# A change to a kernel

A Trainium2 kernel in raw Bass. Each change is traced through the code before it is run; then its result is given, and at the end why.

## The inputs

From the reference program:

~~~python
kernel_name = 'mk_xattn_ffn_d1_seqx_r2_e8ff2b'
~~~

The reference program's inputs, by name, type and shape:

~~~text
x: float32 [2, 2048, 512]
ctx_768: float32 [2, 77, 384]
L0_xattn_Wq: float32 [512, 1024]
L0_xattn_Wk: float32 [384, 1024]
L0_xattn_Wv: float32 [384, 1024]
L0_xattn_Wout: float32 [1024, 512]
L0_xattn_bout: float32 [512]
L0_ffn_W_r: float32 [512, 512]
L0_ffn_W_k: float32 [512, 512]
L0_ffn_W_v: float32 [512, 512]
L0_ffn_mu_r: float32 [512]
L0_ffn_mu_k: float32 [512]
~~~

## The kernel

This version passes the check below. Parts that the changes do not touch are left out, as marked.

~~~python
from contextlib import ExitStack
import concourse.bass as bass
from concourse import mybir
F32 = mybir.dt.float32
F32R = mybir.dt.float32r
ALU = mybir.AluOpType
ACT = mybir.ActivationFunctionType
X = mybir.AxisListType.X
P = 128
Q = 32
HEADS = 8
STRETCH = 1.5
EPS = 1e-5
BANK = 512
def xattn_ffn(nc, x, ctx_768, Wq, Wk, Wv, Wout, bout, W_r, W_k, W_v, mu_r, mu_k, out):
    batches, seq, D = x.shape
    C = ctx_768.shape[2]
    J = ctx_768.shape[0] * ctx_768.shape[1]
    inner = Wq.shape[1]
    DH = inner // HEADS
    assert DH == P and D == 4 * P and C % P == 0 and P < J < 2 * P
    DC = D // P
    CC = C // P
    TILES = batches * seq // P
    GROUP = 4
    GROUPS = TILES // GROUP
    GROUPS_PER_BATCH = seq // P // GROUP
    HPB = BANK // J
    HEAD_BANKS = [(b, min(b + HPB, HEADS)) for b in range(0, HEADS, HPB)]
    assert len(HEAD_BANKS) == 3 and GROUPS_PER_BATCH == 4
    SCALE = float(DH) ** -0.5
    HJ = HEADS * J
    QK = 2 * J
    FULL = QK // Q
    REST = QK - FULL * Q
    BLOCKS = FULL + 2
    WIDE = BLOCKS * Q
# ... lines 38 to 40 left out
    HIGH_ROWS = ONE1 + 1 - (FULL + 1) * Q
    SPLIT = J // Q
    FIRST = J - SPLIT * Q
    assert 0 < FIRST < Q and Q - REST < REST
    P_GROUPS = [(0, 4), (4, 8), (8, BLOCKS)]
    EARLY = HEAD_BANKS[1][1]
# ... lines 47 to 50 left out
    x_dram = nc.dram_tensor("x_rows", (TILES * P, D), F32, kind="Internal").ap()
    p_dram = nc.dram_tensor("prob_rows", (TILES * P, 4 * WIDE), F32, kind="Internal").ap()
    act_dram = nc.dram_tensor("square_rows", (TILES * P, D), F32, kind="Internal").ap()
    x2_dram = nc.dram_tensor("x2_rows", (TILES * P, D), F32, kind="Internal").ap()
    with ExitStack() as stack:
        base = -(-nc.sbuf_base // 64) * 64
        cursor = [base]
        def size_of(shape):
            n = 4
            for s in shape[1:]:
                n *= s
            return -(-n // 32) * 32
        def sb(name, shape, dt=F32, at=None):
            offset = cursor[0] if at is None else at
            if at is None:
                cursor[0] += size_of(shape)
            assert offset + size_of(shape) <= nc.sbuf_top, (name, offset, size_of(shape), nc.sbuf_top)
            return nc.alloc_sbuf_tensor_at(name, shape, dt, offset=offset)
# ... lines 69 to 167 left out
        def bank(name):
            return stack.enter_context(nc.psum_tensor(name, [P, BANK], F32))
        S = [bank(f"scores{i}") for i in range(3)]
        T = [bank(f"ffn{i}") for i in range(3)]
        O = bank("attended")
        XB = bank("spare")
        def sem(name):
            return stack.enter_context(nc.semaphore(name))
# ... lines 176 to 218 left out
        mixed_split = {w: sem(f"x{w}_split") for w in "kr"}
        halo_zeroed, halo_kept, halo_ready = sem("halo_zeroed"), sem("halo_kept"), sem("halo_ready")
        k_done, relu_ready, square_ready = sem("k_done"), sem("relu_ready"), sem("square_ready")
        act_stored, act_landed, act_turned, act_hi_ready, act_split = (
# ... lines 223 to 225 left out
        r_done, gate_ready, kv_done, gated, out_ready = (
            sem("r_done"), sem("gate_ready"), sem("kv_done"), sem("gated"), sem("out_ready"))
        def begun(n):
            return not isinstance(n, int) or n >= 0
        def is_tile(t):
            return not isinstance(t, int) or 0 <= t < TILES
        def turned_by_pe(t):
            return isinstance(t, int) and t < 2
        def is_last(t):
            return isinstance(t, int) and t == TILES - 1
        def place(g, s):
            return 4 * g + s
        def comes_in_steps(t):
            return is_tile(t) and not (isinstance(t, int) and t < 6)
        def turns(eng, step):
            with eng.Fori(1, GROUPS - 1) as g:
                for s in range(GROUP):
                    step(g, s)
            for s in range(GROUP):
                step(GROUPS - 1, s)
            step(GROUPS, 0)
        def x_view(rows):
            return rows[:].rearrange("p (c k) -> p c k", k=P)
        def in_quarters(rows):
            return rows[:].rearrange("p (c q i) -> p c q i", q=4, i=Q)
        def by_quarter(rows):
            return rows[:].rearrange("p (q c i) -> p c q i", q=4, i=Q)
        def head_columns(h):
            return h // 2, slice((h % 2) * J, (h % 2 + 1) * J)
        def score_banks(t):
            return T if isinstance(t, int) and t == 1 else S
        WQ_BANKS = T + [XB]
        A_BANKS = [S, T]
        V_BANKS = [XB, T[0], T[1]]
        B_BANKS = [S[0], S[1], S[2], XB]
        LAST_BANKS = [XB, S[2]]
        block = stack.enter_context(nc.Block())
        @block.sync
        def _(sp):
            wq_rows = Wq.rearrange("(c p) n -> p c n", p=P)
            def load_rows(dst, src, loaded):
                sp.dma_start(dst[:], src.rearrange("(c p) n -> p c n", p=P)).then_inc(loaded, 16)
            def load_x_in(i):
                sp.dma_start(x_in[i][:], xt[i * P:(i + 1) * P, :]).then_inc(x_loaded[i], 16)
# ... lines 270 to 280 left out
            def load_quarters(w, src):
                rows = src.rearrange("(b i) (q k) -> q i b k", i=Q, q=4)
                for q in range(4):
                    sp.dma_start(raw_w[w][q * Q:(q + 1) * Q, :, :], rows[q]).then_inc(ffn_loaded[w], 16)
# ... lines 285 to 289 left out
            def load_bias():
                sp.wait_ge(bias_cleared, 1)
                bias = bout.rearrange("(a d) -> a d", a=1)
                for row in (ONE1 % Q, ONE2 % Q):
                    sp.dma_start(bias_rows[row:row + 1, :], bias).then_inc(bias_loaded, 16)
            def store_x(t):
                sp.wait_ge(xn_ready, t + 1)
                sp.dma_start(x_dram[bass.ds(t * P, P), :], normed[:]).then_inc(xn_stored, 16)
            def hand(to, dram, t, landed):
                rows = dram[bass.ds(t * P, P), :].rearrange("(r i) (q k) -> q i r k", i=Q, q=4)
                for q in range(4):
                    sp.dma_start(to[q * Q:(q + 1) * Q, :].rearrange("i (r k) -> i r k", r=4), rows[q]
                                 ).then_inc(landed, 16)
            def hand_x(t):
                sp.wait_ge(xn_stored, 16 * (t - 1))
                if begun(t - 3):
                    sp.wait_ge(x_turned, t)
                hand(handed, x_dram, t, xn_handed)
            def store_probs(t, slot):
                sp.wait_ge(probs_ready, t + 1)
                sp.dma_start(p_dram[bass.ds(t * P, P), :], probs[slot][:].rearrange("p q k -> p (q k)")
                             ).then_inc(probs_stored, 16)
            def hand_probs(t):
                sp.wait_ge(probs_stored, 16 * (t + 1))
                sp.nop(nofuse=True)
                if begun(t - 1):
                    sp.wait_ge(probs_turned, t)
                rows = p_dram[bass.ds(t * P, P), :].rearrange("(r i) (q k) -> q i r k", i=Q, q=4)
                for q in range(4):
                    sp.dma_start(probs_handed[q * Q:(q + 1) * Q, :, :], rows[q]).then_inc(probs_landed, 16)
            def store_x2(t):
                sp.wait_ge(xn2_ready, t + 1)
                sp.dma_start(x2_dram[bass.ds(t * P, P), :], normed2[:]).then_inc(xn2_stored, 16)
            def hand_x2(t):
                sp.wait_ge(xn2_stored, 16 * (t + 1))
                if begun(t - 1):
                    sp.wait_ge(xn2T_ready, t)
                hand(handed2, x2_dram, t, xn2_handed)
            def store_squares(t):
                sp.wait_ge(square_ready, t + 1)
                sp.dma_start(act_dram[bass.ds(t * P, P), :], act[:]).then_inc(act_stored, 16)
            def hand_squares(t):
                sp.wait_ge(act_stored, 16 * (t + 1))
                if begun(t - 1):
                    sp.wait_ge(act_turned, t)
                hand(act_handed, act_dram, t, act_landed)
            def load_x(t, slot):
                sp.wait_ge(x2_ready, t - 3)
                sp.dma_start(x_in[slot][:], xt[bass.ds(t * P, P), :]).then_inc(x_loaded[slot], 16)
            def store(t, slot):
                sp.wait_ge(out_ready, t + 1)
                sp.dma_start(yt[bass.ds(t * P, P), :], x2[slot][:]).then_inc(stored[slot], 16)
            def store_last():
                rows = yt[(TILES - 1) * P:TILES * P, :]
                for i in range(2):
                    cols = slice(i * D // 2, (i + 1) * D // 2)
                    sp.wait_ge(last_ready, i + 1)
                    sp.dma_start(rows[:, cols], x2[3][:, cols]).then_inc(stored[3], 16)
            def step(g, s):
                t = place(g, s)
                if comes_in_steps(t + 3):
                    store_x(t + 3)
                store(t - 3, (s + 1) % 4)
                if comes_in_steps(t + 3):
                    hand_x(t + 3)
                if is_tile(t + 1):
                    hand_probs(t + 1)
                if is_tile(t + 2):
                    store_probs(t + 2, s % 2)
                if is_tile(t + 4):
                    load_x(t + 4, s)
                if is_tile(t) and not is_last(t):
                    store_x2(t)
                if is_tile(t - 1) and not is_last(t - 1):
                    store_squares(t - 1)
                if is_tile(t) and not is_last(t):
                    hand_x2(t)
                if is_tile(t - 1) and not is_last(t - 1):
                    hand_squares(t - 1)
            load_bias()
            store_x(2)
            hand_x(2)
            sp.wait_ge(consts_ready, 1)
            store_probs(0, 0)
            sp.dma_start(x_early[0][:], xt[4 * P:5 * P, :]).then_inc(early_loaded[0], 16)
            with nc.allow_non_contiguous_dma(reason="two vectors of 512 as columns"):
                for w, src in (("k", mu_k), ("r", mu_r)):
                    for q in range(4):
                        part = src[q * P:(q + 1) * P].rearrange("(k i) -> i k", i=Q)
                        sp.dma_start(mu[w][q * Q:(q + 1) * Q, :], part).then_inc(mu_loaded, 16)
            sp.dma_start(x_early[1][:], xt[5 * P:6 * P, :]).then_inc(early_loaded[1], 16)
            store_x(3)
            hand_probs(0)
            hand_x(3)
            store_probs(1, 1)
            store_x(4)
            hand_probs(1)
            hand_x(4)
            store_probs(2, 0)
            store_x2(0)
            hand_probs(2)
            hand_x2(0)
            store_x(5)
            load_x(4, 0)
            hand_x(5)
            store_probs(3, 1)
            load_x(5, 1)
            store_x2(1)
            hand_x2(1)
            hand_probs(3)
            load_x(6, 2)
            store_squares(0)
            store_x2(2)
            hand_squares(0)
            hand_x2(2)
            store_probs(4, 0)
            store_x(6)
            hand_x(6)
            hand_probs(4)
            store_squares(1)
            hand_squares(1)
            store_probs(5, 1)
            load_x(7, 3)
            store_x2(3)
            store(0, 0)
            hand_x2(3)
            store_squares(2)
            hand_squares(2)
            turns(sp, step)
            store(TILES - 2, 2)
            store_last()
            for i in range(4):
                sp.wait_ge(stored[i], 16 * (GROUPS + i // 3))
        @block.tensor
        def _(te):
            def three_passes(psum, left, right, first, last):
                te.matmul(psum, left[0], right[0], start=first, stop=False)
                te.matmul(psum, left[0], right[1], start=False, stop=False)
                return te.matmul(psum, left[1], right[0], start=False, stop=last)
            def turn_x(t):
                te.wait_ge(xn_ready, t + 1)
                if begun(t - 1):
                    te.wait_ge(xT_ready, t)
                rows = normed2 if t else normed
                for c in range(DC):
                    last = te.transpose(O[:, c * P:(c + 1) * P], rows[:, c * P:(c + 1) * P], identity[:])
                last.then_inc(x_turned, 1)
            def scores(t):
                te.wait_ge(xT_ready, t + 1)
                hi, lo = x1T if isinstance(t, int) and t == 1 else (xT_hi, xT_lo)
                banks = score_banks(t)
                for b, (h0, h1) in enumerate(HEAD_BANKS):
                    if isinstance(t, int) and t == 1:
                        te.wait_ge(A_ready, 3 * DC)
                        te.wait_ge(vT_ready, 3)
                    elif isinstance(t, int) and t == 2:
                        if b == 0:
                            te.wait_ge(B_ready, FULL)
                        elif b == 1:
                            te.wait_ge(packed_ready, 1)
                        else:
                            te.wait_ge(packed_rows_ready, 1)
                    elif begun(t - 1):
                        te.wait_ge(exp_done, 3 * t + b - 2)
                    n0, n1 = h0 * J, h1 * J
                    for c in range(DC):
                        last = three_passes(banks[b][:, 0:n1 - n0], (hi[:, c, :], lo[:, c, :]),
                                            (A_hi[:, c, n0:n1], A_lo[:, c, n0:n1]), c == 0, c == DC - 1)
                    last.then_inc(scores_done, 1)
            def attend(t):
                if begun(t - 1):
                    te.wait_ge(x2_ready, t)
                for g, (c0, c1) in enumerate(P_GROUPS):
# ... lines 463 to 473 left out
            def ffn_rows(bank, parts, weights, meanwhile=None):
                for c in range(DC):
                    rows = tuple(p[:, c, :] for p in parts)
                    last = three_passes(bank[:], rows, tuple(w[:, c, :] for w in weights), c == 0, c == DC - 1)
                    if c == 0 and meanwhile:
                        meanwhile()
                return last
            def key_rows(t):
                if begun(t - 1):
                    te.wait_ge(relu_ready, t)
                else:
                    te.wait_ge(W_ready, DC)
                te.wait_ge(mixed_split["k"], t + 1)
                ffn_rows(T[1], (mixed_hi["k"], mixed_lo["k"]), WT["k"]).then_inc(k_done, 1)
            def gate_rows(t, meanwhile=None):
                if begun(t - 1):
                    te.wait_ge(gate_ready, t)
                else:
                    te.wait_ge(W_ready, 2 * DC)
                te.wait_ge(mixed_split["r"], t + 1)
                ffn_rows(T[0], (mixed_hi["r"], mixed_lo["r"]), WT["r"], meanwhile).then_inc(r_done, 1)
            def value_rows(t):
                if begun(t - 1):
                    te.wait_ge(gated, t)
                else:
                    te.wait_ge(W_ready, 3 * DC)
                te.wait_ge(act_split, t + 1)
                ffn_rows(T[2], (act_hi, act_lo), WT["v"]).then_inc(kv_done, 1)
            def turn_last_x2():
                te.wait_ge(xn2_ready, TILES)
                te.wait_ge(exp_done, 3 * TILES)
                for c in range(DC):
                    last = te.transpose(S[0][:, c * P:(c + 1) * P], normed2[:, c * P:(c + 1) * P], identity[:])
                last.then_inc(last_turned, 1)
            def turn_last_squares():
                te.wait_ge(square_ready, TILES)
                for c in range(DC):
                    last = te.transpose(S[1][:, c * P:(c + 1) * P], normed[:, c * P:(c + 1) * P], identity[:])
                last.then_inc(act_turned, 1)
            def last_value_rows():
                last_hi, last_lo = mixed_hi["k"], mixed_lo["k"]
                te.wait_ge(act_split, TILES)
                for i, bank in enumerate(LAST_BANKS):
                    cols = slice(i * D // 2, (i + 1) * D // 2)
                    for c in range(DC):
                        last = three_passes(bank[:, 0:D // 2], (last_hi[:, c, :], last_lo[:, c, :]),
                                            tuple(w[:, c, cols] for w in WT["v"]), c == 0, c == DC - 1)
                    last.then_inc(last_done, 1)
            def step(g, s):
# ... lines 523 to 525 left out
                if is_tile(t):
                    attend(t)
                if is_last(t):
                    value_rows(t - 3)
                key_rows(t - 1)
                gate_rows(t - 1, turn_last_x2 if is_last(t) else None)
                if is_last(t - 1):
                    turn_last_squares()
                if not is_last(t + 1):
                    value_rows(t - 2)
                if is_last(t - 1):
                    last_value_rows()
            def values_out(c):
# ... lines 539 to 559 left out
            def keep_busy(n):
                for _ in range(n):
                    te.matmul(T[0][:, 0:P], normed[:, 0:P], normed[:, 0:P], start=True, stop=True)
# ... lines 563 to 645 left out
        def _(act_e):
            copy = nc.scalar.copy
            def x_norm(t, slot):
                act_e.wait_ge(shift1_ready, t + 1)
                if begun(t - 3):
                    act_e.wait_ge(xn_stored, 16 * (t - 2))
                elif begun(t - 2):
                    act_e.wait_ge(x_turned, 1)
                to = x_view((normed, normed2)[t]) if turned_by_pe(t) else by_quarter(normed)
                rows = x_in[slot] if slot is not None else x_early[t - 4]
                rows = x_view(rows) if turned_by_pe(t) else in_quarters(rows)
                nc.scalar.activation(to, rows, ACT.Identity, bias=shift1[:], scale=rstd1[:]).then_inc(xn_ready, 1)
            def x2_norm(t, slot):
                act_e.wait_ge(shift2_ready, t + 1)
                if begun(t - 1):
                    act_e.wait_ge(xn2_stored, 16 * t)
                else:
                    act_e.wait_ge(x_turned, 2)
                to = in_quarters(normed2) if is_last(t) else normed2[:]
                rows = by_quarter(x2[slot]) if is_last(t) else x2[slot][:]
                nc.scalar.activation(to, rows, ACT.Identity, bias=shift2[:], scale=rstd2[:]).then_inc(xn2_ready, 1)
            def x_hi(t):
                act_e.wait_ge(x_turned, t + 1)
                if begun(t - 2):
                    act_e.wait_ge(scores_done, 3 * t)
                copy((x1T[0] if isinstance(t, int) and t == 1 else xT_hi)[:], x_view(O) if turned_by_pe(t) else xT[:]).then_inc(xT_hi_ready, 1)
            def exponentials(t, slot, b):
                h0, h1 = HEAD_BANKS[b]
                if b == 0:
                    if begun(t - 2):
                        act_e.wait_ge(probs_stored, 16 * (t - 1))
                act_e.wait_ge(max_ready, 3 * t + b + 1)
                for h in range(h0, h1):
                    q, cols = head_columns(h)
                    last = nc.scalar.activation(probs[slot][:, q, cols], score_banks(t)[b][:, (h - h0) * J:(h - h0 + 1) * J],
                                                ACT.Exp, bias=neg_max[:, h:h + 1], accum_out=row_sum[:, h:h + 1])
                last.then_inc(exp_done, 1)
            def normalise_early(t, slot):
                act_e.wait_ge(inv_ready, 2 * t + 1)
                for h in range(EARLY):
                    q, cols = head_columns(h)
                    last = nc.scalar.mul(probs[slot][:, q, cols], probs[slot][:, q, cols], inv_sum[:, h:h + 1])
                last.then_inc(normalised_early, 1)
            def pack_hi(t, slot):
                act_e.wait_ge(normalised_early, t + 1)
                act_e.wait_ge(normalised_late, t + 1)
                rest = probs[slot][:, :, FULL * Q:QK]
                copy(probs_high[slot][:, :, HIGH1:HIGH1 + REST], rest)
                copy(probs_high[slot][:, :, HIGH2:HIGH2 + REST], rest).then_inc(high_ready, 1)
            def probs_hi(t, g):
                c0, c1 = P_GROUPS[g]
                if g == 0:
                    act_e.wait_ge(probs_turned, t + 1)
                    if begun(t - 1):
                        act_e.wait_ge(attended, t)
                copy(pT_hi[:, c0:c1, :], pT[:, c0:c1, :]).then_inc(pT_hi_ready, 1)
            def mixed_high(w, t):
                act_e.wait_ge(mixed_ready[w], t + 1)
                copy(mixed_hi[w][:], mixed[w][:]).then_inc(mixed_hi_ready[w], 1)
            def squares_hi(t):
                act_e.wait_ge(act_turned, t + 1)
                if is_last(t):
                    copy(mixed_hi["k"][:], x_view(S[1])).then_inc(act_hi_ready, 1)
                    return
                if begun(t - 1):
                    act_e.wait_ge(kv_done, t)
                copy(act_hi[:], actT[:]).then_inc(act_hi_ready, 1)
            def squares(t):
                act_e.wait_ge(k_done, t + 1)
                if is_last(t):
                    act_e.wait_ge(xn_stored, 16 * (TILES - 2))
                if begun(t - 1):
                    act_e.wait_ge(act_stored, 16 * t)
                nc.scalar.activation(act[:], T[1][:], ACT.Relu).then_inc(relu_ready, 1)
                act_e.wait_ge(relu_ready, t + 1)
                to, rows = (in_quarters(normed), by_quarter(act)) if is_last(t) else (act[:], act[:])
                nc.scalar.activation(to, rows, ACT.Square).then_inc(square_ready, 1)
            def open_gate(t, half):
                act_e.wait_ge(r_done, t + 1)
                if begun(t - 2):
                    act_e.wait_ge(out_ready, t - 1)
                nc.scalar.activation(gate[half][:], T[0][:], ACT.Tanh, scale=0.5).then_inc(gate_ready, 1)
            def weights_hi(w):
                for c in range(DC):
                    act_e.wait_ge(W_turned, 3 * DC if w == "k" else DC * "krv".index(w) + DC)
                    if w == "v":
                        nc.scalar.mul(WT[w][0][:, c, :], turned_w[w][:, c, :], 0.5).then_inc(W_hi_ready, 1)
                    else:
                        copy(WT[w][0][:, c, :], turned_w[w][:, c, :]).then_inc(W_hi_ready, 1)
            def values_hi(c):
                act_e.wait_ge(B_done, c + 1)
                bank = B_BANKS[c % len(B_BANKS)]
                if c < FULL:
                    copy(B_hi[:, c, :], bank[:]).then_inc(B_hi_ready, 1)
                else:
                    copy(B_packed[:, 0, :], bank[:]).then_inc(packed_ready, 1)
            def packed_values_hi():
                act_e.wait_ge(packed_rows_ready, 1)
                copy(packed_high[:], packed_rows[:]).then_inc(packed_hi_ready, 1)
            def step(g, s):
                t = place(g, s)
                if comes_in_steps(t + 3):
                    x_norm(t + 3, (s + 3) % 4)
                if is_tile(t + 2):
                    exponentials(t + 2, s % 2, 0)
                mixed_high("k", t - 1)
                if is_tile(t + 2):
                    exponentials(t + 2, s % 2, 1)
                if not is_last(t) and not is_last(t - 1):
                    squares_hi(t - 2)
                mixed_high("r", t - 1)
                if is_tile(t + 2):
                    exponentials(t + 2, s % 2, 2)
                    normalise_early(t + 2, s % 2)
                    pack_hi(t + 2, s % 2)
                if is_tile(t + 3):
                    x_hi(t + 3)
                if is_tile(t):
                    x2_norm(t, s)
                if is_last(t) or is_last(t - 1):
                    squares_hi(t - 2)
                squares(t - 1)
                if is_tile(t + 1):
                    for i in range(3):
                        probs_hi(t + 1, i)
                open_gate(t - 1, (s + 1) % 2)
                if is_last(t - 1):
                    squares_hi(t - 1)
            nc.scalar.dma_start(ctx1[:], ctx_rows[P:J, :]).then_inc(ctx_loaded, 16)
            act_e.wait_ge(ctxT_turned, 1)
            copy(ctxT[:], XB[:, 0:CC * J].rearrange("p (c j) -> p c j", j=J)).then_inc(ctxT_ready, 1)
            for b, (h0, h1) in enumerate(HEAD_BANKS):
                act_e.wait_ge(keys_shifted, b + 1)
                for h in range(h0, h1):
                    last = nc.scalar.activation(kT[:, h, :], S[b][:, (h - h0) * J:(h - h0 + 1) * J], ACT.Identity,
                                                bias=key_shift[:, h:h + 1], scale=STRETCH * SCALE)
                last.then_inc(kT_ready, 1)
            for h in range(1, HEADS, 2):
                act_e.wait_ge(wq_turned, h + 1)
                copy(wqT[:, h, :], WQ_BANKS[h % len(WQ_BANKS)][:]).then_inc(wqT_odd_ready, 1)
            for c in range(DC):
                for b, (h0, h1) in enumerate(HEAD_BANKS):
                    act_e.wait_ge(A_done, 3 * c + b + 1)
                    copy(A_hi[:, c, h0 * J:h1 * J], A_BANKS[c % 2][b][:, 0:(h1 - h0) * J]).then_inc(A_hi_ready, 1)
                if c == 0:
                    x_norm(0, 0)
                if c == 2:
                    x_norm(1, 1)
            x_hi(0)
            for b, (h0, h1) in enumerate(HEAD_BANKS):
                act_e.wait_ge(values_done, b + 1)
                copy(vT[:, h0:h1, :], V_BANKS[b][:, 0:(h1 - h0) * J].rearrange("p (h j) -> p h j", j=J)
                     ).then_inc(vT_ready, 1)
            x_norm(2, 2)
            x_hi(1)
            for b in range(3):
                exponentials(0, 0, b)
            normalise_early(0, 0)
            pack_hi(0, 0)
            x_norm(3, 3)
            exponentials(1, 1, 0)
            for b in range(1, 3):
                values_hi(2 * b - 2)
                values_hi(2 * b - 1)
                exponentials(1, 1, b)
            values_hi(4)
            x_hi(2)
            values_hi(5)
            for c in range(6, FULL + 1):
                values_hi(c)
            normalise_early(1, 1)
            packed_values_hi()
            for i in range(3):
                probs_hi(0, i)
            pack_hi(1, 1)
            x_norm(4, None)
            weights_hi("k")
            x_hi(3)
            for b in range(3):
                exponentials(2, 0, b)
            normalise_early(2, 0)
            pack_hi(2, 0)
            weights_hi("r")
            for i in range(3):
                probs_hi(1, i)
            x2_norm(0, 0)
            x_norm(5, None)
            for b in range(3):
                exponentials(3, 1, b)
            x_hi(4)
            normalise_early(3, 1)
            pack_hi(3, 1)
            weights_hi("v")
            x2_norm(1, 1)
            for i in range(3):
                probs_hi(2, i)
            for w in "kr":
                mixed_high(w, 0)
            for b in range(3):
                exponentials(4, 0, b)
            normalise_early(4, 0)
            x_hi(5)
            pack_hi(4, 0)
            squares(0)
            x2_norm(2, 2)
            mixed_high("k", 1)
# ... lines 852 to 860 left out
            normalise_early(5, 1)
            squares(1)
            mixed_high("k", 2)
            pack_hi(5, 1)
# ... lines 865 to 869 left out
            for i in range(3):
                probs_hi(4, i)
            squares(2)
            open_gate(2, 0)
            turns(act_e, step)
        @block.vector
        def _(dve):
            v = nc.vector
            def low_part(dst, value, hi):
                return v.tensor_tensor(dst, value, hi.bitcast(F32), ALU.subtract)
            def statistics(rows, raw, stats, raw_ready, stats_ready, t):
                v.bn_stats(raw[:], rows[:]).then_inc(raw_ready, 1)
                dve.wait_ge(raw_ready, t + 1)
                dve.nop(nofuse=True)
                v.bn_aggr(stats[:], raw[:]).then_inc(stats_ready, 1)
            def x_statistics(t, slot, loads):
                if slot is None:
                    dve.wait_ge(early_loaded[t - 4], 16)
                else:
                    dve.wait_ge(x_loaded[slot], 16 * loads)
                if begun(t - 1):
                    dve.wait_ge(shift1_ready, t)
                statistics(x_in[slot] if slot is not None else x_early[t - 4], raw1, stats1, raw1_ready, stats1_ready, t)
            def turn_blocks(dst, src, width):
                blocks = "p (r k i) -> p r k i"
                return v.transpose(dst.rearrange("p k (r i) -> p r k i", i=Q),
                                   src.rearrange(blocks, r=4, k=width, i=Q))
            def x_turn(t):
                dve.wait_ge(xn_handed, 64 * (t - 1))
                dve.wait_ge(scores_done, 3 * t)
                turn_blocks(xT[:], handed[:], DC).then_inc(x_turned, 1)
            def x_lo(t):
                dve.wait_ge(xT_hi_ready, t + 1)
                hi, lo = x1T if isinstance(t, int) and t == 1 else (xT_hi, xT_lo)
                low_part(lo[:], x_view(O) if turned_by_pe(t) else xT[:], hi[:]).then_inc(xT_ready, 1)
            def x2_turn(t):
                if begun(t - 1):
                    dve.wait_ge(halo_kept, t)
                    dve.wait_ge(mixed_ready["r"], t)
                if is_last(t):
                    dve.wait_ge(last_turned, 1)
                    v.tensor_copy(xn2T[:, :, 1:P + 1], x_view(S[0])).then_inc(xn2T_ready, 1)
                    return
                dve.wait_ge(xn2_handed, 64 * (t + 1))
                turn_blocks(xn2T[:, :, 1:P + 1], handed2[:], DC).then_inc(xn2T_ready, 1)
            def squares_turn(t):
                dve.wait_ge(act_landed, 64 * (t + 1))
                if begun(t - 1):
                    dve.wait_ge(kv_done, t)
                turn_blocks(actT[:], act_handed[:], DC).then_inc(act_turned, 1)
            def squares_lo(t):
                dve.wait_ge(act_hi_ready, t + 1)
                if is_last(t):
                    low_part(mixed_lo["k"][:], x_view(S[1]), mixed_hi["k"][:]).then_inc(act_split, 1)
                    return
                low_part(act_lo[:], actT[:], act_hi[:]).then_inc(act_split, 1)
            def probs_turn(t):
                dve.wait_ge(probs_landed, 64 * (t + 1))
                if begun(t - 1):
                    dve.wait_ge(attended, t)
                else:
                    dve.wait_ge(packed_rows_ready, 1)
                turn_blocks(pT[:], probs_handed[:].rearrange("p r k -> p (r k)"), BLOCKS).then_inc(probs_turned, 1)
            def probs_lo(t, g):
                c0, c1 = P_GROUPS[g]
                c1 = min(c1, FULL)
                dve.wait_ge(pT_hi_ready, 3 * t + g + 1)
                low_part(pT_lo[:, c0:c1, :], pT[:, c0:c1, :], pT_hi[:, c0:c1, :]).then_inc(pT_ready, 1)
            def maxima(t, b):
                h0, h1 = HEAD_BANKS[b]
                dve.wait_ge(scores_done, 3 * t + b + 1)
                v.tensor_reduce(neg_max[:, h0:h1], score_banks(t)[b][:, 0:(h1 - h0) * J].rearrange("p (h j) -> p h j", j=J),
                                X, ALU.max, negate=True).then_inc(max_ready, 1)
            def inverse_early(t):
                dve.wait_ge(exp_done, 3 * t + 2)
                if begun(t - 1):
                    dve.wait_ge(normalised_early, t)
                v.reciprocal(inv_sum[:, 0:EARLY], row_sum[:, 0:EARLY]).then_inc(inv_ready, 1)
            def normalise_late(t, slot):
                dve.wait_ge(exp_done, 3 * t + 3)
                v.reciprocal(inv_sum[:, EARLY:HEADS], row_sum[:, EARLY:HEADS]).then_inc(inv_ready, 1)
                dve.wait_ge(inv_ready, 2 * t + 2)
                heads = probs[slot][:, EARLY // 2, 0:QK].rearrange("p (h j) -> p h j", j=J)
                scale = inv_sum[:, EARLY:HEADS].unsqueeze(2).to_broadcast([P, HEADS - EARLY, J])
                v.tensor_tensor(heads, heads, scale, ALU.mult).then_inc(normalised_late, 1)
            def pack_lo(t, slot):
                dve.wait_ge(high_ready, t + 1)
                rest = probs[slot][:, :, FULL * Q:QK]
                low_part(rest, rest, probs_high[slot][:, :, HIGH1:HIGH1 + REST]).then_inc(probs_ready, 1)
            def add_x(t, g, slot):
                dve.wait_ge(attended, t + 1)
                if begun(t - 4):
                    dve.wait_ge(stored[slot], 16 * g)
                    dve.wait_ge(x_loaded[slot], 16 * g + 16)
                v.tensor_tensor(x2[slot][:], O[:], x_in[slot][:], ALU.add).then_inc(x2_ready, 1)
                dve.wait_ge(x2_ready, t + 1)
                if begun(t - 1):
                    dve.wait_ge(shift2_ready, t)
                statistics(x2[slot], raw2, stats2, raw2_ready, stats2_ready, t)
            def mix_change(t):
                dve.wait_ge(xn2T_ready, t + 1)
                if begun(t - 1):
                    dve.wait_ge(halo_ready, t)
                else:
                    dve.wait_ge(halo_zeroed, 1)
                v.tensor_tensor(delta[:], xn2T[:, :, 1:P + 1], xn2T[:, :, 0:P], ALU.subtract).then_inc(delta_ready, 1)
            def mix(w, t):
                dve.wait_ge(delta_ready, t + 1)
                if begun(t - 1):
                    dve.wait_ge(r_done if w == "r" else k_done, t)
                for c in range(DC):
                    last = v.scalar_tensor_tensor(out=mixed[w][:, c, :], in0=delta[:, c, :], scalar=mu[w][:, c:c + 1],
                                                  in1=xn2T[:, c, 0:P], op0=ALU.mult, op1=ALU.add)
                last.then_inc(mixed_ready[w], 1)
            def mixed_low(w, t):
                dve.wait_ge(mixed_hi_ready[w], t + 1)
                low_part(mixed_lo[w][:], mixed[w][:], mixed_hi[w][:]).then_inc(mixed_split[w], 1)
            def open_values(t, half):
                dve.wait_ge(gate_ready, t + 1)
                dve.wait_ge(kv_done, t + 1)
                v.scalar_tensor_tensor(out=gate[half][:], in0=gate[half][:], scalar=1.0, in1=T[2][:],
                                       op0=ALU.add, op1=ALU.mult).then_inc(gated, 1)
            def last_rows():
                dve.wait_ge(gate_ready, TILES)
                for i, bank in enumerate(LAST_BANKS):
                    cols = slice(i * D // 2, (i + 1) * D // 2)
                    dve.wait_ge(last_done, i + 1)
                    v.scalar_tensor_tensor(out=gate[1][:, cols], in0=gate[1][:, cols], scalar=1.0,
                                           in1=bank[:, 0:D // 2], op0=ALU.add, op1=ALU.mult).then_inc(last_gated, 1)
                    dve.wait_ge(last_gated, i + 1)
                    v.tensor_tensor(x2[3][:, cols], gate[1][:, cols], x2[3][:, cols], ALU.add).then_inc(last_ready, 1)
            def weights_turn(w, blocks):
                dve.wait_ge(ffn_loaded[w], 64)
                if w == "v":
                    dve.wait_ge(W_turned, 2 * DC)
                to = turned_w[w][:].rearrange("p k (b r i) -> p b r k i", r=4, i=Q)
                for b in blocks:
                    rows = raw_w[w][:, 4 * b:4 * b + 4, :].rearrange("p r (k i) -> p r k i", i=Q)
                    v.transpose(to[:, b], rows).then_inc(W_turned, 1)
            def weights_lo(w, chunks=range(DC)):
                for c in chunks:
                    hi, lo = WT[w][0][:, c, :], WT[w][1][:, c, :]
                    dve.wait_ge(W_hi_ready, DC * "krv".index(w) + c + 1)
                    if w == "v":
                        v.scalar_tensor_tensor(out=lo, in0=turned_w[w][:, c, :], scalar=0.5, in1=hi.bitcast(F32),
                                               op0=ALU.mult, op1=ALU.subtract).then_inc(W_ready, 1)
                    else:
                        low_part(lo, turned_w[w][:, c, :], hi).then_inc(W_ready, 1)
            def values_lo(c):
                dve.wait_ge(B_hi_ready, c + 1)
                low_part(B_lo[:, c, :], B_BANKS[c % len(B_BANKS)][:], B_hi[:, c, :]).then_inc(B_ready, 1)
            def pack_values():
                dve.wait_ge(bias_loaded, 32)
                dve.wait_ge(B_done, BLOCKS)
                v.tensor_tensor(packed_rows[:], B_BANKS[(FULL + 1) % len(B_BANKS)][:], bias_rows[:], ALU.add
                                ).then_inc(packed_rows_ready, 1)
            def pack_values_lo():
                dve.wait_ge(packed_hi_ready, 1)
                dve.wait_ge(rows_marked, 1)
                low_part(packed_part[:], packed_rows[:], packed_high[:]).then_inc(packed_lo_ready, 1)
                dve.wait_ge(packed_lo_ready, 1)
                v.tensor_scalar(packed_part[:], packed_part[:], low_rows[:], None, ALU.mult).then_inc(packed_part_ready, 1)
                dve.wait_ge(packed_part_ready, 1)
                v.scalar_tensor_tensor(out=B_packed[:, 1, :], in0=packed_high[:].bitcast(F32), scalar=high_rows[:],
                                       in1=packed_part[:], op0=ALU.mult, op1=ALU.add).then_inc(packed_ready, 1)
            def step(g, s):
                t = place(g, s)
                if comes_in_steps(t + 3):
                    x_statistics(t + 3, (s + 3) % 4, g + (s + 3) // 4 + 1)
                ends = is_last(t) or is_last(t - 1)
                if not ends:
                    open_values(t - 3, (s + 1) % 2)
                if is_tile(t + 2):
# ... lines 1043 to 1046 left out
                if ends:
                    mixed_low("k", t - 1)
                if is_last(t):
                    add_x(t, g, s)
                if is_tile(t + 2):
                    maxima(t + 2, 1)
                if not ends:
                    squares_turn(t - 2)
                mix("r", t - 1)
                if is_tile(t + 2):
                    maxima(t + 2, 2)
                    inverse_early(t + 2)
                if not ends:
                    mixed_low("k", t - 1)
                    squares_lo(t - 2)
                mixed_low("r", t - 1)
                if is_tile(t + 2):
                    normalise_late(t + 2, s % 2)
                    pack_lo(t + 2, s % 2)
                if is_last(t - 1):
                    open_values(t - 3, (s + 1) % 2)
                if ends:
                    squares_turn(t - 2)
                    squares_lo(t - 2)
                if is_last(t):
                    open_values(t - 3, (s + 1) % 2)
                elif is_tile(t):
                    add_x(t, g, s)
                if is_tile(t + 3):
                    x_turn(t + 3)
                if is_tile(t + 1):
                    probs_turn(t + 1)
                if is_tile(t + 3):
                    x_lo(t + 3)
                if is_tile(t + 1):
                    for i in range(3):
                        probs_lo(t + 1, i)
                if is_last(t - 1):
                    squares_lo(t - 1)
                    open_values(t - 2, s % 2)
            v.memset(normed[:, 0:P], 1.0).then_inc(busy_ready, 1)
            for b, (h0, h1) in enumerate(HEAD_BANKS):
                dve.wait_ge(keys_done, b + 1)
                v.tensor_reduce(key_sum[:, h0:h1], S[b][:, 0:(h1 - h0) * J].rearrange("p (h j) -> p h j", j=J),
                                X, ALU.add).then_inc(keys_summed, 1)
                dve.wait_ge(keys_summed, b + 1)
                v.tensor_scalar(key_shift[:, h0:h1], key_sum[:, h0:h1], (1.0 - STRETCH) * SCALE / J, None, ALU.mult
                                ).then_inc(keys_shifted, 1)
            for h in range(0, HEADS, 2):
                dve.wait_ge(wq_turned, h + 1)
                v.tensor_copy(wqT[:, h, :], WQ_BANKS[h % len(WQ_BANKS)][:]).then_inc(wqT_even_ready, 1)
            x_statistics(0, 0, 1)
            for c in range(DC):
                for b, (h0, h1) in enumerate(HEAD_BANKS):
                    dve.wait_ge(A_hi_ready, 3 * c + b + 1)
                    low_part(A_lo[:, c, h0 * J:h1 * J], A_BANKS[c % 2][b][:, 0:(h1 - h0) * J],
                             A_hi[:, c, h0 * J:h1 * J]).then_inc(A_ready, 1)
                if c == 1:
                    x_statistics(1, 1, 1)
            x_lo(0)
            x_statistics(2, 2, 1)
            x_lo(1)
            weights_turn("k", range(0, 2))
            maxima(0, 0)
            weights_turn("k", range(2, 4))
            maxima(0, 1)
            x_statistics(3, 3, 1)
            maxima(0, 2)
            weights_turn("r", range(0, 2))
            inverse_early(0)
            normalise_late(0, 0)
            maxima(1, 0)
            weights_turn("r", range(2, 4))
            pack_lo(0, 0)
            weights_turn("v", range(0, 1))
            maxima(1, 1)
            weights_turn("v", range(1, 3))
            maxima(1, 2)
            weights_turn("v", range(3, 4))
            for c in range(4):
                values_lo(c)
            x_turn(2)
            values_lo(4)
            inverse_early(1)
            values_lo(5)
            x_lo(2)
            for c in range(6, 8):
                values_lo(c)
            normalise_late(1, 1)
            values_lo(8)
            pack_values()
            probs_turn(0)
            x_statistics(4, None, 1)
            for i in range(3):
                probs_lo(0, i)
            pack_lo(1, 1)
            pack_values_lo()
            x_turn(3)
            for b in range(3):
                maxima(2, b)
            x_lo(3)
            weights_lo("k", range(0, 2))
            inverse_early(2)
            normalise_late(2, 0)
            weights_lo("k", range(2, 4))
            add_x(0, 0, 0)
            pack_lo(2, 0)
            probs_turn(1)
            x_statistics(5, None, 1)
            for i in range(3):
                probs_lo(1, i)
            for b in range(3):
                maxima(3, b)
            weights_lo("r")
            x_turn(4)
            inverse_early(3)
            x_lo(4)
            normalise_late(3, 1)
            add_x(1, 0, 1)
            pack_lo(3, 1)
            x2_turn(0)
            probs_turn(2)
            mix_change(0)
            for i in range(3):
                probs_lo(2, i)
            dve.wait_ge(mu_loaded, 128)
            for w in "kr":
                mix(w, 0)
            for b in range(3):
                maxima(4, b)
            for w in "kr":
                mixed_low(w, 0)
            inverse_early(4)
            x_turn(5)
            normalise_late(4, 0)
            x_lo(5)
            x2_turn(1)
            pack_lo(4, 0)
            mix_change(1)
            add_x(2, 0, 2)
            probs_turn(3)
            mix("k", 1)
            x_statistics(6, 2, 2)
            for i in range(3):
                probs_lo(3, i)
            mixed_low("k", 1)
            mix("r", 1)
            maxima(5, 0)
            mixed_low("r", 1)
            maxima(5, 1)
            squares_turn(0)
            maxima(5, 2)
            weights_lo("v", range(0, 2))
            x2_turn(2)
            inverse_early(5)
            squares_lo(0)
            weights_lo("v", range(2, 4))
            mix_change(2)
            normalise_late(5, 1)
            mix("k", 2)
            x_turn(6)
            mixed_low("k", 2)
            pack_lo(5, 1)
            x_lo(6)
            mix("r", 2)
            mixed_low("r", 2)
            squares_turn(1)
            add_x(3, 0, 3)
            squares_lo(1)
            probs_turn(4)
            open_values(0, 0)
            for i in range(3):
                probs_lo(4, i)
            turns(dve, step)
            last_rows()
        @block.gpsimd
        def _(pool):
            gp = nc.gpsimd
            def inverse_root(stats, var, rstd, shift, stats_ready, var_ready, rstd_ready, shift_ready, norm_ready, n):
                pool.wait_ge(stats_ready, n + 1)
                if begun(n - 1):
                    pool.wait_ge(norm_ready, n)
                pool.nop(nofuse=True)
                gp.tensor_scalar(var[:], stats[:, 1:2], EPS, 1.0, ALU.add, ALU.mult).then_inc(var_ready, 1)
                pool.wait_ge(var_ready, n + 1)
                gp.tensor_tensor(rstd[:], var[:], minus_half[:], ALU.pow).then_inc(rstd_ready, 1)
                pool.wait_ge(rstd_ready, n + 1)
                pool.nop(nofuse=True)
                gp.tensor_scalar(shift[:], stats[:, 0:1], rstd[:], -1.0, ALU.mult, ALU.mult).then_inc(shift_ready, 1)
            def x_root(t):
                inverse_root(stats1, var1, rstd1, shift1, stats1_ready, var1_ready, rstd1_ready, shift1_ready,
                             xn_ready, t)
            def x2_root(t):
                inverse_root(stats2, var2, rstd2, shift2, stats2_ready, var2_ready, rstd2_ready, shift2_ready,
                             xn2_ready, t)
            def keep_halo(t, pick):
                pool.wait_ge(xn2T_ready, t + 1)
                pool.nop(nofuse=True)
                gp.tensor_copy(halo[:, :, 1:4], xn2T[:, :, P:P + 1].to_broadcast([P, DC, 3])).then_inc(halo_kept, 1)
                pool.wait_ge(halo_kept, t + 1)
                pool.wait_ge(mixed_ready["r"], t + 1)
                pool.nop(nofuse=True)
                gp.tensor_copy(xn2T[:, :, 0:1], halo[:, :, bass.ds(pick, 1)]).then_inc(halo_ready, 1)
            def output(t, half, slot):
                pool.wait_ge(gated, t + 1)
                gp.tensor_tensor(x2[slot][:], gate[half][:], x2[slot][:], ALU.add).then_inc(out_ready, 1)
            def pick_columns():
                pool.wait_ge(vT_ready, 3)
                pool.wait_ge(picked_cleared, 1)
                quarter = vT[:].rearrange("p (q h) j -> p q (h j)", q=4)
                rest = quarter[:, :, FULL * Q:QK]
                high1, high2 = HIGH1 - FULL * Q, HIGH2 - (FULL + 1) * Q
                gp.tensor_copy(picked[:, :, 0, 0:FIRST], quarter[:, :, SPLIT * Q:J])
                gp.tensor_copy(picked[:, :, 1, FIRST:Q], quarter[:, :, J:(SPLIT + 1) * Q])
                gp.tensor_copy(picked[:, :, 2, 0:REST], rest)
                gp.tensor_copy(picked[:, :, 2, high1:Q], rest[:, :, 0:Q - high1])
                gp.tensor_copy(picked[:, :, 3, 0:REST - (Q - high1)], rest[:, :, Q - high1:REST])
                gp.tensor_copy(picked[:, :, 3, high2:high2 + REST], rest).then_inc(picked_ready, 1)
            def step(g, s):
                t = place(g, s)
                if comes_in_steps(t + 3):
                    x_root(t + 3)
                if not is_last(t):
                    output(t - 3, (s + 1) % 2, (s + 1) % 4)
                if is_last(t):
                    x2_root(t)
                if is_tile(t):
                    keep_halo(t - 1, g & (GROUPS_PER_BATCH - 1) if s == 0 else 1)
                if is_tile(t) and not is_last(t):
                    x2_root(t)
                if is_last(t):
                    output(t - 3, (s + 1) % 2, (s + 1) % 4)
                if is_last(t - 1):
                    output(t - 2, s % 2, (s + 2) % 4)
            gp.memset(identity[:], 0.0).then_inc(identity_zeroed, 1)
            pool.wait_ge(identity_zeroed, 1)
            gp.affine_select(out=identity[:], in_=identity[:], compare_op=ALU.not_equal, fill=1.0, base=0,
                             pattern=[[-1, P]], channel_multiplier=1).then_inc(identity_ready, 1)
            gp.memset(minus_half[:], -0.5)
            gp.memset(halo[:], 0.0)
            for rows in probs:
                gp.memset(rows[:, :, ONE2 + 1:WIDE], 0.0)
                gp.memset(rows[:, :, ONE1:ONE1 + 1], 1.0)
                last = gp.memset(rows[:, :, ONE2:ONE2 + 1], 1.0)
            last.then_inc(consts_ready, 1)
            gp.memset(high_rows[:], 0.0).then_inc(rows_zeroed, 1)
            pool.wait_ge(rows_zeroed, 1)
            for q in range(4):
                last = gp.memset(high_rows[q * Q:q * Q + HIGH_ROWS, :], 1.0)
            last.then_inc(high_marked, 1)
            pool.wait_ge(high_marked, 1)
            gp.tensor_scalar(low_rows[:], high_rows[:], -1.0, 1.0, ALU.mult, ALU.add).then_inc(rows_marked, 1)
            gp.memset(picked[:], 0.0).then_inc(picked_cleared, 1)
            gp.memset(bias_rows[:], 0.0).then_inc(bias_cleared, 1)
            x_root(0)
            x_root(1)
            x_root(2)
            x_root(3)
            pick_columns()
            x_root(4)
            pool.wait_ge(packed_lo_ready, 1)
            gp.memset(xn2T[:, :, 0:1], 0.0).then_inc(halo_zeroed, 1)
            x2_root(0)
            x_root(5)
            x2_root(1)
            keep_halo(0, 1)
            x2_root(2)
            keep_halo(1, 1)
            x_root(6)
            keep_halo(2, 1)
            x2_root(3)
            output(0, 0, 0)
            turns(pool, step)
_INS = ["x", "ctx_768", "L0_xattn_Wq", "L0_xattn_Wk", "L0_xattn_Wv", "L0_xattn_Wout", "L0_xattn_bout",
        "L0_ffn_W_r", "L0_ffn_W_k", "L0_ffn_W_v", "L0_ffn_mu_r", "L0_ffn_mu_k"]
def kernel(**inputs):
    import numpy as _np
    import concourse.bacc as _bacc
    from concourse import mybir as _mybir
    from concourse.bass_utils import run_bass_kernel_spmd as _run
    nc = _bacc.Bacc("TRN2", target_bir_lowering=False, num_devices=1)
    arrays, args = {}, []
    for name in _INS:
        a = _np.ascontiguousarray(inputs[name])
        arrays[f"in_{name}"] = a
        args.append(nc.dram_tensor(f"in_{name}", a.shape, _mybir.dt.from_np(a.dtype), kind="ExternalInput").ap())
    shape = inputs["x"].shape
    args.append(nc.dram_tensor("out_0", shape, _mybir.dt.float32, kind="ExternalOutput").ap())
    xattn_ffn(nc, *args)
    r = _run(nc, [arrays], core_ids=[0])
    return r.results[0]["out_0"]
~~~

## The check

Each version is built for the chip and then run in the instruction-level simulator with its race detector on. The run must end, and the outputs must be finite and agree with the reference within bounds. A version can fail by a data race, a semaphore race, a deadlock, NaN or inf, wrong values, a read of memory that it has not written, or a refusal by the build. The simulator fills memory that was never written with NaN and refuses most reads of bytes that still belong to an earlier tile.

## Change 1, to the kernel above

~~~diff
--- before.py
+++ after.py
@@ -372,15 +372,15 @@
             sp.wait_ge(consts_ready, 1)
             store_probs(0, 0)
             sp.dma_start(x_early[0][:], xt[4 * P:5 * P, :]).then_inc(early_loaded[0], 16)
+            store_x(3)
+            hand_probs(0)
+            hand_x(3)
             with nc.allow_non_contiguous_dma(reason="two vectors of 512 as columns"):
                 for w, src in (("k", mu_k), ("r", mu_r)):
                     for q in range(4):
                         part = src[q * P:(q + 1) * P].rearrange("(k i) -> i k", i=Q)
                         sp.dma_start(mu[w][q * Q:(q + 1) * Q, :], part).then_inc(mu_loaded, 16)
             sp.dma_start(x_early[1][:], xt[5 * P:6 * P, :]).then_inc(early_loaded[1], 16)
-            store_x(3)
-            hand_probs(0)
-            hand_x(3)
             store_probs(1, 1)
             store_x(4)
             hand_probs(1)
@@ -764,10 +764,13 @@
                     x2_norm(t, s)
                 if is_last(t) or is_last(t - 1):
                     squares_hi(t - 2)
-                squares(t - 1)
+                if not is_last(t + 1):
+                    squares(t - 1)
                 if is_tile(t + 1):
                     for i in range(3):
                         probs_hi(t + 1, i)
+                if is_last(t + 1):
+                    squares(t - 1)
                 open_gate(t - 1, (s + 1) % 2)
                 if is_last(t - 1):
                     squares_hi(t - 1)
@@ -1132,9 +1135,9 @@
             x_lo(2)
             for c in range(6, 8):
                 values_lo(c)
-            normalise_late(1, 1)
             values_lo(8)
             pack_values()
+            normalise_late(1, 1)
             probs_turn(0)
             x_statistics(4, None, 1)
             for i in range(3):
@@ -1311,8 +1314,8 @@
             x2_root(1)
             keep_halo(0, 1)
             x2_root(2)
+            x_root(6)
             keep_halo(1, 1)
-            x_root(6)
             keep_halo(2, 1)
             x2_root(3)
             output(0, 0, 0)
~~~

### Trace

1. The hunks in order.
   - SP prologue: `store_x(3)`, `hand_probs(0)`, `hand_x(3)` move ahead of the eight `mu` loads and the `x_early[1]` load.
   - ACT `step`: at t = TILES-2 only, `squares(t - 1)` moves behind the three `probs_hi(t + 1, i)`. It touches act, T[1], pT_hi, relu_ready and square_ready.
   - DVE prologue: `normalise_late(1, 1)` moves behind `values_lo(8)` and `pack_values()`. It touches inv_sum, probs[1] and inv_ready.
   - Pool prologue: `x_root(6)` moves ahead of `keep_halo(1, 1)`. It touches var1, rstd1, shift1 and halo.

2. SP: can the new order block? `hand_x(3)` waits xn_stored 32, from stores 2 and 3, both issued before it. It also waits x_turned 3, from `x_turn(2)`, which needs xn_handed 64 and scores_done 6. Neither needs mu or x_early[1]. `x_statistics(5)` waits early_loaded[1] 16 and comes later on DVE; `dve.wait_ge(mu_loaded, 128)` still counts 8 x 16. The moved loads carry no waits, so the hands lose no guard. Closed.

3. ACT at t = TILES-2: `probs_hi(t+1, 0)` waits probs_turned t+2 and attended t+1. `probs_turn(t+1)` needs probs_landed 64(t+2); SP issues `hand_probs(t+1)` ahead of `store_squares(t-1)`. `attend(t)` is partly left out, but in the printed PE step it precedes `key_rows(t-1)`. DVE's earlier `squares_turn(t-2)` uses squares(t-2), from the previous ACT step. None needs square_ready t.

4. Same hunk: `is_last(t + 1)` is False for a loop register, so trips in Fori keep the old place, and each step issues squares exactly once. `key_rows(t)` waits relu_ready t directly, so T[1] is not overwritten early. `open_gate` still follows. No fault here.

5. DVE: three HEAD_BANKS give three heads per bank and EARLY = 6. `normalise_late(1)` raises inv_ready from 3 to 4, after `inverse_early(1)` as before. Does `pack_values` need it? It waits bias_loaded 32 and B_done BLOCKS; `values_out` is left out, but ACT's printed feeders `values_hi` all precede `pack_hi(1,1)`, the consumer of normalised_late 2. On ACT, `packed_values_hi` and `probs_hi(0)` need pack_values and `probs_turn(0)`, neither behind normalised_late. The next row_sum writes, `exponentials(2)`, wait for maxima(2), which DVE issues after its own inv_ready 4 wait. Closed by those counts.

6. Pool: can `x_root(6)` block? It needs stats1_ready 7 and xn_ready 6. `x_statistics(6)` precedes `mix("r", 1)` and `x2_turn(2)`, the first users of keep_halo(1)'s results or its partner. The old keep_halo(1) already waited mixed_ready["r"] 2, later on DVE than those statistics. `x_norm(5)` does not need the halo. No deadlock.

7. What stood between the halo copies? Previously keep_halo(1), x_root(6), keep_halo(2): after keep_halo(1)'s last copy, Pool waited on var_ready 7 and rstd_ready 7, increments of later Pool instructions. Now keep_halo(2) follows directly. The last copy of keep_halo(1) reads `halo[:, :, bass.ds(pick, 1)]`, column 1, and increments halo_ready to 2. keep_halo(2) writes `halo[:, :, 1:4]`, covering column 1, after only `pool.wait_ge(xn2T_ready, 3)` and a nop.

8. Does xn2T_ready 3 imply halo_ready 2? `x2_turn(2)` waits halo_kept 2, mixed_ready["r"] 2 and xn2_handed 192. halo_kept 2 is the first copy of keep_halo(1); the halo_ready 2 wait sits in `mix_change(2)`, after x2_turn(2). shift2_ready 3 came from x2_root(2), before keep_halo(1). No chain reaches the second copy's completion. A nop is a sequencer instruction and, by the Trainium skill's PSUM page, does not wait for completion.

9. Does Pool's queue order close it? The GPSIMD page of the Trainium skill says completion does not hold back the next Pool instruction. Both copies stay on each core's own partitions, so silicon may order them per core. By semaphores the read and the write are unordered. Every other halo pair has a root with its completion waits between: keep_halo(0), x2_root(2), x_root(6), keep_halo(1); each `step` has x2_root(t). DVE guards the same hazard on itself, where x2_turn waits mixed_ready["r"].

10. Hunks one to three close. The fault met first is the unguarded write-after-read on halo column 1 between keep_halo(1) and keep_halo(2). It should be reported as a data race even if the values survive; the remaining doubt is whether the detector accepts Pool's own order for a read followed by a write.

Verdict before the run: it fails with a data race (chance of passing: 35 in 100).

### Result

The version failed with a data race.

~~~text
RaceCondition: Single-core race (core 0)
WRITE(halo_105) without proper synchronization with prior op READ(halo_105) which is Pool instruction #64, but this WRITE is only synchronized with Pool instructions through #63.
Prior Instruction I-4651 :  PL TensorCopy out=[dt.float32@xn2T_98_set:[[516, 128], [129, 4]]] in=[dt.float32@halo_105_set+1:[[16, 128], [4, 4]]]  update:S[halo_ready]++1
Current Instruction I-4654 :  PL TensorCopy out=[dt.float32@halo_105_set+1:[[16, 128], [4, 4], [1, 3]]] in=[dt.float32@xn2T_98_set+128:[[516, 128], [129, 4], [0, 3]]]  update:S[halo_kept]++1
~~~

## Trying a fix

Steps 7 to 10 found it: I-4651 (#64) is `keep_halo(1, 1)`'s last copy, reading `halo_105`; I-4654 is `keep_halo(2, 1)`'s overwriting copy, synchronized only through #63. The early `x_root(6)` removed the intervening completion waits. Only this adjacent pair needs `halo_ready` 2.

~~~diff
--- before.py
+++ after.py
@@ -1317,4 +1317,5 @@
             x_root(6)
             keep_halo(1, 1)
+            pool.wait_ge(halo_ready, 2)
             keep_halo(2, 1)
             x2_root(3)
~~~

The second increment of `halo_ready` comes from the reading copy, so the wait orders the read before the overwrite. It cannot deadlock: that copy is already issued on Pool and its own waits do not depend on `keep_halo(2, 1)`. `x_root(6)` stays early and every count is unchanged. The remaining risk is a fault of the SP, ACT or DVE moves hidden by this race; the printed waits show none, but some lines are left out. Chance of passing: 87 in 100.

The patched version passed the check.

The run confirms that the wait removes the reported race and that none hidden behind it stops the check; it was not run on a chip. The patch cures the fault with a real completion wait and keeps every hunk, though none was tested alone. It gives up only the overlap of Q7 cores across these two calls. Moving `x_root(6)` back between them would also mend it, but would undo that hunk.

## Why change 1 failed

The rule, from the message, is that Pool's program order alone does not order a read before a later write. Before the change, the waits inside `x_root(6)`, on increments of later Pool instructions, supplied that order.

The GPSIMD page says each Q7 core starts the next instruction when it finishes its own share. Both copies cover 128 partitions from the same start, so by that page only the checker objects.

The trace in hindsight. The forecast was right. Steps 7 and 8 decided it: the removed root and the missing chain to `halo_ready` 2. The result settles step 10's doubt: the checker does not accept Pool's own order for a read followed by a write. Step 5 is wrong twice. "three heads per bank" holds for two banks only; 8 heads in three banks are 3, 3 and 2. "neither behind normalised_late" is wrong for `probs_turn(0)`, which DVE now issues right after `normalise_late(1, 1)`. That still cannot block, because that call waits `exp_done` 6 from `exponentials(1, 1, b)`, issued earlier on ACT. Step 3 flagged `attend` and step 5 flagged `values_out` as left out; neither bears on the fault, and the patched version passed with both hunks in place.

To carry over. When a Pool block is moved from between two calls that reuse a buffer, check whether its completion waits were all that ordered the earlier read before the later write, since for the checker Pool's issue order alone does not order a read before a later write.
